# A change to a kernel

A Trainium2 kernel in raw Bass. Each change is traced through the code before it is run; then its result is given, and at the end why.

## The inputs

From the reference program:

~~~python
kernel_name = 'mk_adj_resnorm_d4_adj_r2_c228e2'
~~~

The reference program's inputs, by name, type and shape:

~~~text
x: float32 [4096, 64]
adj: int32 [4096, 4096]
L0_gnn_entity_embs: float32 [4096, 64]
L0_gnn_W: float32 [64, 64]
L0_gnn_a: float32 [128, 1]
L1_gnn_W: float32 [64, 64]
L1_gnn_a: float32 [128, 1]
L2_gnn_a: float32 [128, 1]
L3_gnn_a: float32 [128, 1]
~~~

## The kernel

This version passes the check below.

~~~python
from contextlib import ExitStack
import concourse.bass as bass
from concourse import mybir
ALU = mybir.AluOpType
ACT = mybir.ActivationFunctionType
AX = mybir.AxisListType
F32 = mybir.dt.float32
BF16 = mybir.dt.bfloat16
U8 = mybir.dt.uint8
I32 = mybir.dt.int32
RMAX = bass.bass_isa.ReduceOp.max
P = 128
SLOPE = (0.2, 0.2, 0.01, 0.2)
ELU, NONE, RELU = "elu", "none", "relu"
OUTPUT = (ELU, ELU, NONE, RELU)
EPS = 1e-5
ROWS_AT = (2, 4, 14, 22)
FAST_RANGE = 60.0
TINY = 1e-38
MAGIC = float(0x5F3759DF)
def build(nc, x, adj, ent, W0, a0, W1, a1, a2, a3, out):
    N, F = x.shape
    NB = N // P
    SB = 4
    NS = NB // SB
    CW = SB * P
    F1 = F + 1
    RING = 4
    CHUNK = 1024
    NCH = N // CHUNK
    LAYERS = 4
    HALF = N // 2
    TR = 4
    MR = 8
    HB = NB // 2
    ctx = ExitStack()
    with ctx:
        def sb(name, shape, dt):
            return ctx.enter_context(nc.sbuf_tensor(name, shape, dt))
        def ps(name):
            return ctx.enter_context(nc.psum_tensor(name, [P, 512], F32))
        def sem(name):
            return ctx.enter_context(nc.semaphore(name))
        h = [sb("h0", [P, NB, F1], F32), sb("h1", [P, NB, F1], F32)]
        agg = sb("agg", [P, NB, F1], F32)
        tmp = sb("tmp", [P, NB, F1], F32)
        identf = sb("identf", [P, P], F32)
        identb = sb("identb", [P, P], BF16)
        onesf = sb("onesf", [P, P], F32)
        picks = sb("picks", [65, P], BF16)
        wmat = sb("wmat", [F, 2, F], F32)
        acol = sb("acol", [F, LAYERS, 2], F32)
        arep = sb("arep", [F, P], F32)
        wt = sb("wt", [F, 2, F], F32)
        wrow = sb("wrow", [P, LAYERS, 2, F], F32)
        E = sb("E", [F1, 2, F1], F32)
        colsum = sb("colsum", [F1, P], F32)
        meanrow = sb("meanrow", [P, F1], F32)
        scol = sb("scol", [P, NB], F32)
        dcol = sb("dcol", [P, NB], F32)
        ycol = sb("ycol", [P, NB], F32)
        st = sb("st", [P, 8, NB], F32)
        ext = sb("ext", [P, 4], F32)
        exta = sb("exta", [P, 4], F32)
        drow = sb("drow", [P, N], F32)
        nat = sb("nat", [P, 2, SB, N], BF16)
        junk = sb("junk", [P, CHUNK], BF16)
        rmax = sb("rmax", [P, SB, NCH], F32)
        sm = sb("sm", [P, 8, SB], F32)
        diag = sb("diag", [P, 2, SB, P], F32)
        xrow = sb("xrow", [P, CW], F32)
        s2hi = sb("s2hi", [65, CW], BF16)
        s2r = sb("s2r", [65, CW], F32)
        s2mid = sb("s2mid", [65, CW], BF16)
        s2rows = sb("s2rows", [65, CW], BF16)
        U = sb("U", [P, RING, CW], F32)
        stg = sb("stg", [P, 2, NB, CW], U8)
        numT = sb("numT", [F1, CW], F32)
        numF = sb("numF", [P, HALF], F32)
        choice = sb("choice", [P, 1], I32)
        qcol = sb("qcol", [P, NB], F32)
        wcol = sb("wcol", [P, NB], F32)
        rcol = sb("rcol", [P, NB], F32)
        VW = sb("VW", [P, NB, F], F32)
        MT = sb("MT", [F, 2 * F], F32)
        EF = sb("EF", [P, 2, F1], F32)
        T = nat[:, 0].rearrange("p k j -> p (k j)").bitcast(F32).rearrange("p (t i) -> p t i", t=TR)
        mring = stg[:, 0].rearrange("p b i -> p (b i)").rearrange("p (t i) -> p t i", i=HALF)
        Wp = [ps(f"Wp{i}") for i in range(RING)]
        acc = ps("acc")
        rowp = [ps("rowp0"), ps("rowp1")]
        natp = ps("natp")
        maskT = nc.dram_tensor("maskT", [P, NB * N], U8, kind="Internal").ap()
        loaded = sem("loaded")
        consts = sem("consts")
        setup_pe = sem("setup_pe")
        setup_dve = sem("setup_dve")
        setup_act = sem("setup_act")
        hready = sem("hready")
        out_ready = sem("out_ready")
        adj_v = adj.rearrange("(p b) j -> b p j", b=NB)
        nat_j = nat[:, :, :, :].rearrange("p h k (j b) -> p h k b j", b=NB)
        drow_b = drow[:, :].rearrange("p (j b) -> p b j", b=NB)
        x_v = x.rearrange("(p b) f -> p b f", b=NB)
        ent_v = ent.rearrange("(p b) f -> p b f", b=NB)
        out_v = out.rearrange("(p b) f -> p b f", b=NB)
        mask_v = maskT.rearrange("p (b i) -> p b i", b=NB)
        first_path_sem = sem("paths")
        path = {n: sem(n) for n in (
            "diag_d", "drow_mm", "drow_ok", "cs_mm", "cs_ok", "mr_mm", "mr_ok",
            "landed0", "landed1", "landed2", "landed3", "landed4", "landed5", "landed6", "landed7",
            "binned", "diag_ok", "rows_mm", "rows_ev", "rows_ok", "turned", "saved", "stored0", "stored1",
            "w_full", "u_full", "p_full", "acc_full", "numt_ok", "nat_mm", "agg_ok",
            "f_in", "f_exp", "f_vw", "f_diag", "f_rmm", "f_row", "f_t", "f_pv", "f_num",
            "f_nat") + tuple(f"f_mask{i}" for i in range(MR))}
        L = [path | {n: sem(f"{n}_{l}") for n in (
            "ext_ready", "ext_all", "choice", "elu_in", "elu_out", "layer", "left", "go")} for l in range(LAYERS)]
        block = ctx.enter_context(nc.Block())
        def src(l):
            return 1 if l == 0 else (l + 1) % 2
        def res(l):
            return 0 if l == 0 else (l + 1) % 2
        def dst(l):
            return 0 if l == 0 else l % 2
        def branch(eng, l, general, fast):
            if l == 0:
                general(l)
                return
            eng.wait_ge(L[l]["choice"], 1)
            eng.wait_ge(L[l - 1]["go"], 1)
            narrow = eng.value_load(choice[0:1, 0:1], min_val=0, max_val=1)
            with eng.If(narrow):
                fast(l)
            with eng.Else():
                general(l)
        @block.sync
        def _(sp):
            sp.dma_start(h[0][:, :, 0:F], x_v).then_inc(loaded, 16)
            sp.dma_start(h[1][:, :, 0:F], ent_v).then_inc(loaded, 16)
            sp.dma_start(wmat[:, 0, :], W0).then_inc(loaded, 16)
            sp.dma_start(wmat[:, 1, :], W1).then_inc(loaded, 16)
            for l, a in enumerate((a0, a1, a2, a3)):
                for t in range(2):
                    sp.dma_start(acol[:, l, t:t + 1], a[F * t:F * t + F, :]).then_inc(loaded, 16)
            def general(l):
                S = L[l]
                for half in range(2):
                    sp.sem_inc(S[f"stored{half}"], 16)
                with sp.Fori(0, N - 2 * CW + 1, 2 * CW) as i0:
                    for half in range(2):
                        sp.wait_ge(S["saved"], i0 + (half + 1) * CW)
                        sp.dma_start(mask_v[:, :, bass.ds(i0 + half * CW, CW)], stg[:, half]).then_inc(
                            S[f"stored{half}"], 16)
                for half in range(2):
                    sp.wait_ge(S[f"stored{half}"], 16 + 16 * NS // 2)
            def fast(l):
                S = L[l]
                for half in range(2):
                    with sp.Fori(0, NB * N - MR * N + 1, MR * N) as at:
                        for u in range(MR):
                            first = sp.compute_val(at + (u * N + HALF * half))
                            sp.wait_ge(S["f_t"], at // N + half * NB + u + 1)
                            sp.dma_start(mring[:, u], maskT[:, bass.ds(first, HALF)]).then_inc(
                                S[f"f_mask{u}"], 16)
            for l in range(LAYERS):
                S = L[l]
                branch(sp, l, general, fast)
                sp.wait_ge(S["left"], 4)
                for n in path.values():
                    sp.sem_clear(n)
                sp.drain().then_inc(S["go"], 1)
            sp.wait_ge(L[LAYERS - 1]["layer"], 1)
            sp.dma_start(out_v, h[dst(LAYERS - 1)][:, :, 0:F]).then_inc(out_ready, 16)
            sp.wait_ge(out_ready, 16)
        @block.gpsimd
        def _(pool):
            nc.gpsimd.memset(identf[:], 0.0).then_inc(consts, 1)
            pool.wait_ge(consts, 1)
            nc.gpsimd.affine_select(out=identf[:], in_=identf[:], compare_op=ALU.not_equal, fill=1.0, base=0,
                                    pattern=[[-1, P]], channel_multiplier=1).then_inc(consts, 1)
            def general(l):
                S = L[l]
                def load(s, half):
                    for k in range(SB):
                        pool.dma_start(nat[:, half, k, :], adj_v[s * SB + k]).then_inc(
                            S[f"landed{half * SB + k}"], 16)
                load(0, 0)
                with pool.Fori(0, NS // 2) as J:
                    pool.wait_ge(S["turned"], J * 2 * NB + NB)
                    load(J * 2 + 1, 1)
                    pool.wait_ge(S["turned"], J * 2 * NB + 2 * NB)
                    load((J * 2 + 2) % NS, 0)
            def fast(l):
                S = L[l]
                pool.wait_ge(S["f_exp"], 2)
                nc.gpsimd.tensor_tensor(VW[:, :, 0:F - 1], h[src(l)][:, :, 0:F - 1],
                                        wcol[:, :].unsqueeze(2).to_broadcast([P, NB, F - 1]),
                                        ALU.mult).then_inc(S["f_vw"], 1)
            for l in range(LAYERS):
                S = L[l]
                pool.wait_ge(S["ext_ready"], 1)
                nc.gpsimd.partition_all_reduce(exta[:, 0:2], ext[:, 0:2], P, RMAX).then_inc(S["ext_all"], 1)
                branch(pool, l, general, fast)
                pool.drain().then_inc(S["left"], 1)
        @block.tensor
        def _(pe):
            pe.wait_ge(setup_dve, 1)
            for m in range(2):
                nc.tensor.matmul(rowp[0][0:F, F * m:F * m + F], wmat[:, m, :], identf[0:F, 0:F],
                                 start=True, stop=True).then_inc(setup_pe, 1)
            for l in range(LAYERS):
                for t in range(2):
                    n = 2 * l + t
                    pe.wait_ge(setup_dve, 2 + n)
                    rhs = wt[:, l, :] if l < 2 else identf[0:F, 0:F]
                    nc.tensor.matmul(rowp[1][:, 0:F], arep[:, :], rhs, start=True, stop=True).then_inc(setup_pe, 1)
            pe.wait_ge(setup_dve, 2 + 2 * LAYERS)
            for m in range(2):
                nc.tensor.matmul(rowp[0][:, F * m:F * m + F], MT[:, :], wmat[:, 1, :] if m else identf[0:F, 0:F],
                                 start=True, stop=True).then_inc(setup_pe, 1)
            def colsums(l):
                S = L[l]
                V = h[src(l)]
                e = E[:, 1 if l == 1 else 0, :]
                for b in range(NB):
                    mm = nc.tensor.matmul(natp[0:F1, 0:P], V[:, b, :], onesf[:, :], start=(b == 0), stop=(b == NB - 1))
                mm.then_inc(S["cs_mm"], 1)
                pe.wait_ge(S["cs_ok"], 1)
                nc.tensor.matmul(natp[:, 0:F1], colsum[:, :], e, start=True, stop=True).then_inc(S["mr_mm"], 1)
            def fast(l):
                S = L[l]
                e = 1 if l == 1 else 0
                def rows(c):
                    pe.wait_ge(S["f_diag"], c + 1)
                    if c >= 2:
                        pe.wait_ge(S["f_row"], c - 1)
                    nc.tensor.matmul(rowp[c % 2][:, :], onesf[:, :], diag[:, c % 2], start=True,
                                     stop=True).then_inc(S["f_rmm"], 1)
                def tile(half, b):
                    n = half * NB + b
                    pe.wait_ge(S["f_t"], MR + n + 1)
                    for c in range(SB):
                        a = F * (c % 2)
                        mm = nc.tensor.matmul(Wp[2 * half + c // 2][a:a + F, :], VW[:, b, :],
                                              T[:, n % TR, CW * c:CW * c + CW], start=(b == 0), stop=(b == NB - 1))
                    mm.then_inc(S["f_pv"], 1)
                def natural(half):
                    pe.wait_ge(S["f_num"], 2 * half + 2)
                    for c in range(SB):
                        if c >= 2 or half:
                            pe.wait_ge(S["f_nat"], SB * half + c - 1)
                        a = F * (c % 2)
                        for k in range(SB):
                            at = CW * (c // 2) + P * k
                            mm = nc.tensor.matmul((natp, acc)[c % 2][:, F1 * k:F1 * k + F1],
                                                  numF[a:a + F, at:at + P], EF[a:a + F, e, :], start=True, stop=True)
                        mm.then_inc(S["nat_mm"], 1)
                for c in range(4):
                    rows(c)
                pe.wait_ge(S["f_vw"], 2)
                pe.sem_inc(S["f_pv"], TR)
                for b in range(NB):
                    tile(0, b)
                    if b in ROWS_AT:
                        rows(SB + ROWS_AT.index(b))
                    if b == 26:
                        colsums(l)
                for b in range(NB):
                    tile(1, b)
                    if b == 4:
                        pe.wait_ge(S["mr_ok"], 1)
                        natural(0)
                natural(1)
            def general(l):
                S = L[l]
                V = h[src(l)]
                e = E[:, 1 if l == 1 else 0, :]
                pe.sem_inc(S["turned"], NB)
                colsums(l)
                for c in range(N // CW):
                    pe.wait_ge(S["diag_d"], c + 1)
                    if c >= 2:
                        pe.wait_ge(S["drow_ok"], c - 1)
                    nc.tensor.matmul(rowp[c % 2][:, :], onesf[:, :], diag[:, c % 2], start=True, stop=True).then_inc(
                        S["drow_mm"], 1)
                with pe.Fori(0, NS // 2) as J:
                    for half in range(2):
                        s = J * 2 + half
                        pe.wait_ge(S["diag_ok"], s + 1)
                        for q in range(2):
                            mm = nc.tensor.matmul(rowp[q][:, :], onesf[:, :], diag[:, q], start=True, stop=True)
                        mm.then_inc(S["rows_mm"], 1)
                        pe.wait_ge(S["binned"], s * SB + SB)
                        for t in range(NB + 3):
                            if t < NB:
                                for k in range(SB):
                                    mm = nc.tensor.matmul(Wp[t % RING][:, P * k:P * k + P], nat_j[:, half, k, t, :],
                                                          identb[:, :], start=(k == 0), stop=True,
                                                          skip_group_check=True)
                                mm.then_inc(S["turned"], 1)
                            if 0 <= t - 1 < NB:
                                if t == 1:
                                    pe.wait_ge(S["rows_ok"], s + 1)
                                pe.wait_ge(S["saved"], (s * NB + t) * (CW // NB))
                                nc.tensor.matmul(Wp[(t - 1) % RING][:, :], picks[:, :], s2rows[:, :], start=False,
                                                 stop=True, skip_group_check=True).then_inc(S["w_full"], 1)
                            if 0 <= t - 3 < NB:
                                b = t - 3
                                pe.wait_ge(S["p_full"], s * NB + b + 1)
                                mm = nc.tensor.matmul(acc[0:F1, :], V[:, b, :], U[:, b % RING, :], start=(b == 0),
                                                      stop=(b == NB - 1))
                        mm.then_inc(S["acc_full"], 1)
                        pe.wait_ge(S["numt_ok"], s + 1)
                        for k in range(SB):
                            mm = nc.tensor.matmul(natp[:, F1 * k:F1 * k + F1], numT[:, P * k:P * k + P], e,
                                                  start=True, stop=True)
                        mm.then_inc(S["nat_mm"], 1)
            for l in range(LAYERS):
                pe.wait_ge(hready, l + 1)
                branch(pe, l, general, fast)
                pe.drain().then_inc(L[l]["left"], 1)
        @block.scalar
        def _(act):
            def colsums(l):
                S = L[l]
                act.wait_ge(S["cs_mm"], 1)
                nc.scalar.activation(colsum[:, :], natp[0:F1, 0:P], ACT.Copy).then_inc(S["cs_ok"], 1)
                act.wait_ge(S["mr_mm"], 1)
                nc.scalar.activation(meanrow[:, :], natp[:, 0:F1], ACT.Copy).then_inc(S["mr_ok"], 1)
            def fast(l):
                S = L[l]
                act.wait_ge(S["f_in"], 1)
                nc.scalar.activation(qcol[:, :], st[:, 0, :], ACT.Exp, scale=1.0 - SLOPE[l]).then_inc(S["f_exp"], 1)
                nc.scalar.activation(wcol[:, :], st[:, 0, :], ACT.Exp, scale=SLOPE[l]).then_inc(S["f_exp"], 1)
                nc.scalar.activation(rcol[:, :], st[:, 1, :], ACT.Exp, scale=SLOPE[l] - 1.0).then_inc(S["f_exp"], 1)
                act.wait_ge(S["f_exp"], 2)
                nc.scalar.activation(VW[:, :, F - 1:F], wcol[:, :].unsqueeze(2), ACT.Copy).then_inc(S["f_vw"], 1)
                def rows(c):
                    act.wait_ge(S["f_rmm"], c + 1)
                    nc.scalar.activation(drow[:, CW * c:CW * c + CW], rowp[c % 2][:, :], ACT.Copy).then_inc(
                        S["f_row"], 1)
                for c in range(8):
                    rows(c)
                colsums(l)
                for half in range(2):
                    act.wait_ge(S["f_pv"], TR + NB * (half + 1))
                    for b in range(2):
                        nc.scalar.activation(numF[:, CW * b:CW * b + CW], Wp[2 * half + b][:, :],
                                             ACT.Copy).then_inc(S["f_num"], 1)
                    for c in range(SB):
                        act.wait_ge(S["nat_mm"], SB * half + c + 1)
                        s0 = SB * (SB * half + c)
                        nc.scalar.activation(agg[:, s0:s0 + SB, :], (natp, acc)[c % 2][:, 0:SB * F1].rearrange(
                            "p (k f) -> p k f", k=SB), ACT.Copy).then_inc(S["f_nat"], 1)
                        if c == SB - 1:
                            act.wait_ge(S["f_nat"], SB * half + SB)
                act.sem_inc(S["agg_ok"], NS)
            def general(l):
                S = L[l]
                colsums(l)
                for c in range(N // CW):
                    act.wait_ge(S["drow_mm"], c + 1)
                    nc.scalar.activation(drow_b[:, SB * c:SB * c + SB, :],
                                         rowp[c % 2][:, :].rearrange("p (b j) -> p b j", b=SB), ACT.Copy).then_inc(
                        S["drow_ok"], 1)
                with act.Fori(0, NS // 2) as J:
                    for half in range(2):
                        s = J * 2 + half
                        act.wait_ge(S[f"stored{half}"], 16 * J + 16)
                        act.wait_ge(S["rows_mm"], s + 1)
                        nc.scalar.activation(s2hi[:, :], rowp[0][0:65, :], ACT.Copy).then_inc(S["rows_ev"], 1)
                        nc.scalar.activation(s2rows[0:1, :], rowp[0][0:1, :], ACT.Copy).then_inc(S["rows_ev"], 1)
                        nc.scalar.activation(xrow[:, :], rowp[1][:, :], ACT.Copy).then_inc(S["rows_ev"], 1)
                        for t in range(NB + 2):
                            if t < NB:
                                act.wait_ge(S["turned"], s * NB + t + 1 + NB)
                                nc.scalar.activation(stg[:, half, t, :], Wp[t % RING][:, :], ACT.Relu,
                                                     bias=1.0).then_inc(S["saved"], CW // NB)
                            if t >= 2:
                                b = t - 2
                                act.wait_ge(S["u_full"], s * NB + b + 1)
                                nc.scalar.activation(U[:, b % RING, :], U[:, b % RING, :], ACT.Exp,
                                                     bias=dcol[:, b:b + 1]).then_inc(S["p_full"], 1)
                        act.wait_ge(S["acc_full"], s + 1)
                        nc.scalar.activation(numT[:, :], acc[0:F1, :], ACT.Copy).then_inc(S["numt_ok"], 1)
                        act.wait_ge(S["nat_mm"], s + 1)
                        nc.scalar.activation(agg[:, bass.ts(s, SB), :],
                                             natp[:, 0:SB * F1].rearrange("p (k f) -> p k f", k=SB),
                                             ACT.Copy).then_inc(S["agg_ok"], 1)
            for l in range(LAYERS):
                S = L[l]
                branch(act, l, general, fast)
                act.drain().then_inc(S["left"], 1)
                if OUTPUT[l] == ELU:
                    act.wait_ge(S["elu_in"], 1)
                    nc.scalar.activation(tmp[:, :, 0:F], tmp[:, :, 0:F], ACT.Exp).then_inc(S["elu_out"], 1)
        @block.vector
        def _(dve):
            v = nc.vector
            def then_drain(_):
                dve.drain()
            def rows_of(col, n):
                return col.unsqueeze(2).to_broadcast([P, n, F])
            def scores(l):
                for t, (node, col) in enumerate(((h[res(l)], scol), (h[src(l)], dcol))):
                    v.tensor_tensor(tmp[:, :, 0:F], node[:, :, 0:F],
                                    wrow[:, l, t, :].unsqueeze(1).to_broadcast([P, NB, F]), ALU.mult)
                    dve.drain()
                    v.tensor_reduce(col[:, :], tmp[:, :, 0:F], AX.X, ALU.add)
                    dve.drain()
                v.tensor_scalar(ycol[:, :], dcol[:, :], -(1.0 - SLOPE[l]), None, ALU.mult)
                v.tensor_reduce(ext[:, 0:1], dcol[:, :], AX.X, ALU.max)
                v.tensor_reduce(ext[:, 1:2], dcol[:, :], AX.X, ALU.min, negate=True)
                dve.drain().then_inc(L[l]["ext_ready"], 1)
            v.memset(onesf[:], 1.0)
            v.memset(picks[:], 0.0)
            v.memset(s2rows[:], 0.0)
            for b in range(2):
                v.memset(h[b][:, :, F:F1], 1.0)
            dve.drain()
            for r in (0, 32, 64):
                v.memset(picks[r:r + 1, :], 1.0)
            dve.wait_ge(consts, 2)
            v.tensor_copy(identb[:], identf[:])
            dve.wait_ge(loaded, 16 * 12)
            for m in range(2):
                v.tensor_copy(E[:, m, :], identf[0:F1, 0:F1])
            dve.drain()
            v.tensor_copy(E[0:F, 1, 0:F], wmat[:, 1, :])
            dve.drain().then_inc(setup_dve, 1)
            dve.wait_ge(setup_pe, 2)
            v.tensor_copy(wt[:, :, :], rowp[0][0:F, 0:2 * F].rearrange("p (m f) -> p m f", m=2))
            for l in range(LAYERS):
                for t in range(2):
                    n = 2 * l + t
                    v.tensor_scalar(arep[:, :], onesf[0:F, :], acol[:, l, t:t + 1], None, ALU.mult)
                    dve.drain().then_inc(setup_dve, 1)
                    dve.wait_ge(setup_pe, 3 + n)
                    v.tensor_copy(wrow[:, l, t, :], rowp[1][:, 0:F])
                    dve.drain()
            last = identf[0:F, F - 1:F]
            for q in range(2):
                v.tensor_scalar(MT[:, F * q:F * q + F - 1], identf[0:F, 0:F - 1], last, None, ALU.subtract)
                v.memset(MT[:, F * q + F - 1:F * q + F], 0.0)
            dve.drain().then_inc(setup_dve, 1)
            dve.wait_ge(setup_pe, 2 + 2 * LAYERS + 2)
            v.tensor_copy(EF[:, :, 0:F], rowp[0][:, 0:2 * F].rearrange("p (m f) -> p m f", m=2))
            for m in range(2):
                v.tensor_tensor(EF[:, m, F:F1], identf[:, F - 1:F], identf[:, P - 1:P], ALU.add)
            scores(0)
            dve.drain().then_inc(hready, 1)
            def bounds(l):
                S = L[l]
                dve.wait_ge(S["ext_all"], 1)
                v.tensor_tensor(ext[:, 2:3], exta[:, 0:1], exta[:, 1:2], ALU.add)
                dve.drain()
                if l:
                    v.tensor_scalar(choice[:, :], ext[:, 2:3], FAST_RANGE, None, ALU.is_le)
                    dve.drain().then_inc(S["choice"], 1)
            def fast(l):
                S = L[l]
                v.tensor_scalar(st[:, 0, :], dcol[:, :], exta[:, 0:1], None, ALU.subtract)
                v.tensor_scalar(st[:, 1, :], scol[:, :], exta[:, 0:1], 0.0, ALU.add, ALU.max)
                dve.drain().then_inc(S["f_in"], 1)
                dve.wait_ge(S["f_exp"], 3)
                def rows(c):
                    if c >= 2:
                        dve.wait_ge(S["f_rmm"], c - 1)
                    v.tensor_tensor(diag[:, c % 2], identf[:, :].unsqueeze(1).to_broadcast([P, SB, P]),
                                    rcol[:, SB * c:SB * c + SB].unsqueeze(2).to_broadcast([P, SB, P]),
                                    ALU.mult).then_inc(S["f_diag"], 1)
                def tiles(half, g0, g1):
                    with dve.Fori(g0, g1) as g:
                        for u in range(MR):
                            n = half * NB + u
                            dve.wait_ge(S[f"f_mask{u}"], g * 16 + 16 * (half * (NB // MR) + 1))
                            dve.wait_ge(S["f_pv"], g * MR + n + 1)
                            v.scalar_tensor_tensor(
                                out=T[:, u % TR, :], in0=drow[:, HALF * half:HALF * half + HALF],
                                scalar=qcol[:, bass.ds(g * MR + u, 1)], in1=mring[:, u, :],
                                op0=ALU.max, op1=ALU.mult).then_inc(S["f_t"], 1)
                dve.sem_inc(S["f_t"], MR)
                for c in range(SB + 2):
                    rows(c)
                dve.wait_ge(S["f_row"], SB)
                tiles(0, 0, 1)
                rows(6)
                tiles(0, 1, 2)
                rows(7)
                tiles(0, 2, NB // MR)
                dve.wait_ge(S["f_row"], 2 * SB)
                tiles(1, 0, NB // MR)
            def general(l):
                S = L[l]
                slope = SLOPE[l]
                for c in range(NB // SB):
                    if c >= 2:
                        dve.wait_ge(S["drow_mm"], c - 1)
                    v.tensor_tensor(diag[:, c % 2], identf[:, :].unsqueeze(1).to_broadcast([P, SB, P]),
                                    dcol[:, SB * c:SB * c + SB].unsqueeze(2).to_broadcast([P, SB, P]),
                                    ALU.mult).then_inc(S["diag_d"], 1)
                v.tensor_scalar(ext[:, 3:4], ext[:, 2:3], -2.0, -256.0, ALU.mult, ALU.add)
                v.tensor_scalar(exta[:, 2:3], exta[:, 1:2], -1.0, None, ALU.mult)
                dve.drain()
                dve.wait_ge(S["drow_ok"], N // CW)
                dve.wait_ge(S["drow_mm"], N // CW)
                def binarise(half, k, turn):
                    dve.wait_ge(S[f"landed{half * SB + k}"], turn)
                    v.tensor_scalar(nat[:, half, k, :], nat[:, half, k, :], 0.0, ext[:, 3:4], ALU.is_le, ALU.mult)
                    dve.drain().then_inc(S["binned"], 1)
                def row_max(half, k, c):
                    dve.drain()
                    v.tensor_tensor_reduce(junk[:, :], nat[:, half, k, CHUNK * c:CHUNK * c + CHUNK],
                                           drow[:, CHUNK * c:CHUNK * c + CHUNK], 1.0, -3.0e38, ALU.add, ALU.max,
                                           rmax[:, k, c:c + 1])
                def row_terms(s):
                    dve.drain()
                    v.tensor_reduce(sm[:, 0, :], rmax[:, :, :], AX.X, ALU.max)
                    dve.drain()
                    v.tensor_scalar(sm[:, 1, :], sm[:, 0, :], exta[:, 2:3], None, ALU.max)
                    dve.drain()
                    sc = scol[:, bass.ts(s, SB)]
                    v.tensor_tensor(sm[:, 2, :], sm[:, 1, :], sc, ALU.add)
                    dve.drain()
                    v.scalar_tensor_tensor(out=sm[:, 3, :], in0=sm[:, 2, :], scalar=slope, in1=sm[:, 2, :],
                                           op0=ALU.mult, op1=ALU.max)
                    dve.drain()
                    v.scalar_tensor_tensor(out=sm[:, 4, :], in0=sc, scalar=slope, in1=sm[:, 3, :],
                                           op0=ALU.mult, op1=ALU.subtract)
                    v.tensor_scalar(sm[:, 5, :], sc, 1.0 - slope, None, ALU.mult)
                    dve.drain()
                    v.tensor_tensor(diag[:, :, :, :].rearrange("p q k j -> p (q k) j"),
                                    identf[:, :].unsqueeze(1).to_broadcast([P, 2 * SB, P]),
                                    sm[:, 4:6, :].rearrange("p q k -> p (q k)").unsqueeze(2).to_broadcast(
                                        [P, 2 * SB, P]), ALU.mult).then_inc(S["diag_ok"], 1)
                for k in range(SB):
                    binarise(0, k, 16)
                    for c in range(NCH):
                        row_max(0, k, c)
                row_terms(0)
                with dve.Fori(0, NS // 2) as J:
                    for half in range(2):
                        s = J * 2 + half
                        dve.wait_ge(S["rows_ev"], 3 * s + 3)
                        v.tensor_tensor(s2r[:, :], rowp[0][0:65, :], s2hi[:, :], ALU.subtract)
                        dve.drain()
                        v.tensor_copy(s2mid[:, :], s2r[:, :])
                        dve.drain()
                        v.tensor_copy(s2rows[32:33, :], s2mid[32:33, :])
                        v.tensor_tensor(s2rows[64:65, :], s2r[64:65, :], s2mid[64:65, :], ALU.subtract)
                        dve.drain().then_inc(S["rows_ok"], 1)
                        for t in range(NB):
                            dve.wait_ge(S["w_full"], s * NB + t + 1)
                            v.scalar_tensor_tensor(out=U[:, t % RING, :], in0=xrow[:, :], scalar=ycol[:, t:t + 1],
                                                   in1=Wp[t % RING][:, :], op0=ALU.max,
                                                   op1=ALU.add).then_inc(S["u_full"], 1)
                            if t % 8 == 0:
                                binarise(1 - half, t // 8, 16 * J + (16 if half == 0 else 32))
                            if t % 2 == 1:
                                row_max(1 - half, t // 8, t % 8 // 2)
                        row_terms((s + 1) % NS)
            for l in range(LAYERS):
                S = L[l]
                bounds(l)
                branch(dve, l, general, fast)
                dve.wait_ge(S["agg_ok"], NS)
                dve.wait_ge(S["mr_ok"], 1)
                dve.drain().then_inc(S["left"], 1)
                den = agg[:, :, F:F1].rearrange("p b o -> p (b o)")
                v.tensor_scalar(st[:, 0, :], den, 0.0, None, ALU.is_le)
                dve.drain()
                v.tensor_tensor(tmp[:, :, :], st[:, 0, :].unsqueeze(2).to_broadcast([P, NB, F1]),
                                meanrow[:, :].unsqueeze(1).to_broadcast([P, NB, F1]), ALU.mult)
                dve.drain()
                v.tensor_tensor(agg[:, :, :], agg[:, :, :], tmp[:, :, :], ALU.add)
                dve.drain()
                v.reciprocal(st[:, 1, :], den)
                dve.drain()
                A = agg[:, :, 0:F]
                Z = tmp[:, :, 0:F]
                H = h[res(l)][:, :, 0:F]
                v.tensor_tensor(A, A, rows_of(st[:, 1, :], NB), ALU.mult)
                dve.drain()
                if l == 0:
                    v.tensor_tensor(A, A, H, ALU.add)
                    dve.drain()
                if OUTPUT[l] == ELU:
                    v.tensor_scalar(Z, A, 0.0, None, ALU.min)
                    dve.drain().then_inc(S["elu_in"], 1)
                    dve.wait_ge(S["elu_out"], 1)
                    v.scalar_tensor_tensor(out=A, in0=A, scalar=0.0, in1=Z, op0=ALU.max, op1=ALU.add)
                    dve.drain()
                    v.scalar_tensor_tensor(out=A, in0=A, scalar=-1.0, in1=H, op0=ALU.add, op1=ALU.add)
                elif OUTPUT[l] == RELU:
                    v.scalar_tensor_tensor(out=A, in0=A, scalar=0.0, in1=H, op0=ALU.max, op1=ALU.add)
                else:
                    v.tensor_tensor(A, A, H, ALU.add)
                dve.drain()
                v.tensor_reduce(st[:, 2, :], A, AX.X, ALU.add)
                dve.drain()
                v.tensor_scalar(st[:, 3, :], st[:, 2, :], 1.0 / F, None, ALU.mult)
                dve.drain()
                v.tensor_tensor(A, A, rows_of(st[:, 3, :], NB), ALU.subtract)
                dve.drain()
                v.tensor_tensor(Z, A, A, ALU.mult)
                dve.drain()
                v.tensor_reduce(st[:, 4, :], Z, AX.X, ALU.add)
                dve.drain()
                v.tensor_scalar(st[:, 5, :], st[:, 4, :], 1.0 / F, EPS, ALU.mult, ALU.add)
                dve.drain()
                v.tensor_scalar(st[:, 6, :].bitcast(I32), st[:, 5, :].bitcast(I32), 1, None,
                                ALU.logical_shift_right)
                dve.drain()
                v.tensor_scalar(st[:, 7, :].bitcast(I32), st[:, 6, :].bitcast(I32), -1.0, MAGIC, ALU.mult, ALU.add)
                dve.drain()
                for _ in range(4):
                    v.tensor_tensor(st[:, 6, :], st[:, 7, :], st[:, 7, :], ALU.mult)
                    dve.drain()
                    v.scalar_tensor_tensor(out=st[:, 6, :], in0=st[:, 6, :], scalar=-0.5, in1=st[:, 5, :],
                                           op0=ALU.mult, op1=ALU.mult)
                    dve.drain()
                    v.scalar_tensor_tensor(out=st[:, 7, :], in0=st[:, 6, :], scalar=1.5, in1=st[:, 7, :],
                                           op0=ALU.add, op1=ALU.mult)
                    dve.drain()
                v.tensor_tensor(h[dst(l)][:, :, 0:F], A, rows_of(st[:, 7, :], NB), ALU.mult)
                dve.drain().then_inc(S["layer"], 1)
                if l + 1 < LAYERS:
                    scores(l + 1)
                    dve.drain().then_inc(hready, 1)
_INS = ["x", "adj", "L0_gnn_entity_embs", "L0_gnn_W", "L0_gnn_a", "L1_gnn_W", "L1_gnn_a", "L2_gnn_a", "L3_gnn_a"]
def kernel(**inputs):
    import numpy as _np
    import concourse.bacc as _bacc
    from concourse import mybir as _mybir
    from concourse.bass_utils import run_bass_kernel_spmd as _run
    nc = _bacc.Bacc("TRN2", target_bir_lowering=False, num_devices=1)
    arrays, args = {}, []
    for name in _INS:
        a = _np.ascontiguousarray(inputs[name])
        arrays[f"in_{name}_dram"] = a
        args.append(nc.dram_tensor(f"in_{name}_dram", a.shape, _mybir.dt.from_np(a.dtype), kind="ExternalInput").ap())
    shape = inputs["x"].shape
    res = nc.dram_tensor("out_dram", shape, _mybir.dt.float32, kind="ExternalOutput").ap()
    build(nc, *args, res)
    r = _run(nc, [arrays], core_ids=[0])
    return r.results[0]["out_dram"]
~~~

## The check

Each version is built for the chip and then run in the instruction-level simulator with its race detector on. The run must end, and the outputs must be finite and agree with the reference within bounds. A version can fail by a data race, a semaphore race, a deadlock, NaN or inf, wrong values, a read of memory that it has not written, or a refusal by the build. The simulator fills memory that was never written with NaN and refuses most reads of bytes that still belong to an earlier tile.

## Change 1, to the kernel above

~~~diff
--- before.py
+++ after.py
@@ -15,7 +15,7 @@
 OUTPUT = (ELU, ELU, NONE, RELU)
 EPS = 1e-5
 ROWS_AT = (2, 4, 14, 22)
-FAST_RANGE = 60.0
+FAST_RANGE = -1.0
 TINY = 1e-38
 MAGIC = float(0x5F3759DF)
 def build(nc, x, adj, ent, W0, a0, W1, a1, a2, a3, out):
~~~

### Trace

1. Hunk, one line. `FAST_RANGE = 60.0` becomes `-1.0`. Its sole use is `v.tensor_scalar(choice[:, :], ext[:, 2:3], FAST_RANGE, None, ALU.is_le)` in `bounds(l)` for l = 1..3. It touches the value of `choice`, and through it which arm of `branch` runs. No buffer, bank, semaphore or shape changes.

2. What value does `choice` take? `ext[:, 0:1]` is max d, and `ext[:, 1:2]` is the negated min d. `exta` holds both reduced over partitions, so `ext[:, 2:3]` = max d − min d ≥ 0. The test `>= 0 <= -1.0` is false, so `choice` = 0. That lies within `min_val=0, max_val=1`, and all five engines load the same word. Every layer therefore takes `general`; layer 0 already did so unconditionally. Both arms were already built, so the program's size and operands stay the same.

3. Do the shared semaphores start at zero for general(1)? The sizes that fit `ROWS_AT` and eight `rows` are N = 4096, NB = 32, NS = 8. At the end of layer 0, pool, pe, act and dve each raise `left`, and SP waits for 4. It then clears every `path` entry and drains into `go`. `branch` waits `L[l - 1]["go"]` before any path semaphore is touched. Between `left` and `branch` only the per-layer ones are used (`ext_ready`, `ext_all`, `choice`, `elu_in`, `elu_out`, `layer`), plus `hready`.

4. Is any increment still in flight at the clear? `landed0..3` receive one load before the loop plus four inside it, 5·16 = 80. The last `binarise(0, k, 16*J + 32)` at J = 3 waits 80. `landed4..7` get 64, and the wait at J = 3 is 16·3+16 = 64. `stored0/1` get 16 + 4·16 = 80, and SP waits 16 + 16·8//2 = 80. These are full counts, which is what the Trainium skill's DMA page requires before calling data landed. Nothing is left in flight.

5. Counts within a repeated general layer. `turned`: PE seeds 32. Pool at J = 0 waits 32 for half 1, then 64 for half 0, which is after s = 0 was turned. At J = 3 the waits are 224 and 256; the total is 32 + 256 = 288. `saved`: 16 per tile, 512 per s; SP waits 512, 1024, up to 4096 = 8·32·16. `rows_ev` ends at 24, and dve waits 3·7+3 = 24. `agg_ok` reaches 8 = NS. None depends on l.

6. Could general(l) overwrite what dve reads after its `left`? After `left`, dve still reads `meanrow` and `agg`. ACT's next writes to them follow `wait_ge(S["choice"], 1)`, which dve raises in `bounds(l)` after that tail is drained. PE additionally waits `hready`. `exta[:, 0:2]` is rewritten by Pool only after `ext_ready`, so earlier reads are closed.

7. Is `choice` itself rewritten while an engine still loads the old one? Take SP, the loosest. Its load precedes its seeding of `stored0`; ACT waits on `stored0`, and ACT's later `agg_ok` reaches dve before `bounds(l+1)`. PE is covered through `nat_mm` to ACT, and Pool through `ext_all` of the next layer. All ordered.

8. Memory reuse across layers. `nat`, `stg`, `drow`, `diag`, `U`, `Wp`, `acc`, `rowp`, `natp` and `maskT` are first rewritten after `go`. That follows every engine's drain and SP's `stored` waits. `s2rows` keeps its zeros outside rows 0, 32 and 64 from the setup memset. The ones column of `h` survives, as layer outputs write `0:F` only. `src`/`dst` for l = 1, 2, 3 are 0/1, 1/0, 0/1, never equal.

9. Are the values right for the other slopes? U before Exp is max((1−a)s, −(1−a)d) + a·s − m + mask, and the bias adds d. The first arm gives s+d−m, the second a(s+d)−m, which is the leaky score for a = 0.2 or 0.01. `e` selects W1 for l = 1 and identity after. The mask term −2R−256 drives exp to 0; an empty row has den 0 and takes `meanrow`. m is a row maximum floored at min d, so a small range causes no overflow. The score split into hi, mid and rest keeps near-fp32 accuracy.

10. Does skipping `fast` orphan a wait? `f_*` waits occur only inside `fast`. The joint tail needs `agg_ok` ≥ 8 and `mr_ok` ≥ 1, both supplied by ACT's `general`. No orphan remains.

11. Weighing: the change looks like a slower but equivalent route. The riskiest new access is the reload of `nat` and the restore of `maskT` in layers 1..3, closed by `eng.wait_ge(L[l - 1]["go"], 1)` behind `left` = 4. The residual risk is longer simulation and value tolerance. A pass is expected.

Verdict before the run: it passes the check (chance of passing: 94 in 100).

### Result

The version failed with a semaphore race.

~~~text
SemaphoreRace: Pool (I-923) drains, which waits for semaphore $119 landed4 to reach 128, the software DGE's count for the DMAs it queued on it, but the semaphore is at 64 after being decremented or cleared without a dma_reset: on hardware Pool is still waiting (dma_reset the semaphore before clearing it).
~~~

## Trying a fix

The message says Pool's `pool.drain()` needs `landed4` at 128, the software DGE's count, and finds 64. In one `general`, `load(J * 2 + 1, 1)` queues four DMAs on `landed4`: 4·16 = 64. After layer 0, SP's loop over `path.values()` clears it, but the DGE's count stays at 64. `FAST_RANGE = -1.0` sends layer 1 to `general` too: the count becomes 128, the semaphore 64. Before the change, `fast` could run there and queued no Pool DMA. `landed5` to `landed7` match it; `landed0` to `landed3` would reach 80 against 160. The repair must keep count and semaphore equal. Giving each layer its own uncleared `landed` semaphores does so for either arm; cumulative waits would depend on which arms had run.

~~~diff
--- before.py
+++ after.py
@@ -109,5 +109,4 @@
         path = {n: sem(n) for n in (
             "diag_d", "drow_mm", "drow_ok", "cs_mm", "cs_ok", "mr_mm", "mr_ok",
-            "landed0", "landed1", "landed2", "landed3", "landed4", "landed5", "landed6", "landed7",
             "binned", "diag_ok", "rows_mm", "rows_ev", "rows_ok", "turned", "saved", "stored0", "stored1",
             "w_full", "u_full", "p_full", "acc_full", "numt_ok", "nat_mm", "agg_ok",
@@ -115,5 +114,6 @@
             "f_nat") + tuple(f"f_mask{i}" for i in range(MR))}
         L = [path | {n: sem(f"{n}_{l}") for n in (
-            "ext_ready", "ext_all", "choice", "elu_in", "elu_out", "layer", "left", "go")} for l in range(LAYERS)]
+            "ext_ready", "ext_all", "choice", "elu_in", "elu_out", "layer", "left", "go") + tuple(
+                f"landed{i}" for i in range(2 * SB))} for l in range(LAYERS)]
         block = ctx.enter_context(nc.Block())
         def src(l):
~~~

Each layer's `landed` semaphores start at zero, receive 80 or 64 and leave SP's clear list, so Pool's drain finds the DGE's count on every one. The waits in `binarise` already count from zero within a layer and stay as written. Kernel semaphores rise from 89 to 113, below the 256 on the core, of which some are reserved. The remaining risk is a second fault in layers 1 to 3, such as value tolerance, since `general` ran only in layer 0 before. Chance of passing: 88 in 100.

The patched version passed the check.

The patched version passed, so the run confirms the cure: in every layer the software DGE's count and the semaphore now agree at Pool's drain. It was not run on a chip. All of the change stays; the price is 24 more semaphores. A reset before SP's `sem_clear` would be another place to mend.

## Why change 1 failed

The rule comes from the message: `dma_reset the semaphore before clearing it`, because `sem_clear` leaves the software DGE's own count standing. In the passing kernel the same clear stood. A `general` in one of layers 1 to 3 would have met the same mismatch, so the pass shows that they took `fast`, where Pool queues no DMA. A count of 64 then stood against a cleared `landed4` at their drains, and the check reported nothing there; what a chip would do at those drains was not run. By the message, a chip's Pool would still be waiting, which is a hang (not run).

The trace in hindsight. Step 3 went wrong. It said that SP "then clears every `path` entry" and took a zero semaphore for a full reset. It assumed that the semaphore's value is the only state tied to a DMA, and did not ask what Pool's software DGE remembers of the DMAs it queued. Step 4 had the needed number, 64 for `landed4..7`, but used it only to show that nothing was in flight at the clear. Step 5 then concluded that no count depends on l, which holds for the waits it recounted but not for the DGE's running total.

The printed code showed the risk: `pool.dma_start(...)` on the shared `landed` names now runs in four layers, with SP's `sem_clear` between them, no reset, and a `pool.drain()` after each. Step 11 ranked the reload of `nat` and the restore of `maskT` as riskiest and missed the reuse of the Pool DMA semaphores. The patched version leaves those accesses as they were and passes.

To carry over. When a change makes Pool DMAs run again after their completion semaphores were cleared or decremented, compare the software DGE's running total with the semaphore at the next Pool drain, and look for a `dma_reset` or fresh semaphores.
